# Graph layer, expert layer, graph attention and LSTM over sorted edges

A Trainium2 kernel in raw Bass, and a series of changes to it. Each change is traced through the code, then its result is given.

The kernel sorts 200000 edges into blocks of 128 nodes, then runs a graph layer, an expert layer, a graph attention layer and an LSTM layer, one stage after another. Most stages open their own SBUF tensors and an `nc.Block` in which several of the sync, gpsimd, tensor, scalar and vector engines run separate programs. The edge stages make `TURNS` = 104 turns over items of 128 edge slots, 16 items a turn: gpsimd gathers rows by index in quarters of four items, the vector engine builds one-hot matrices `pick` from `iota` and `LO`, and the tensor engine multiplies them into PSUM banks. Explicit semaphores order the engines, with thresholds computed from the turn and the quarter or pair of items, and some counts start at a seed so that the first turn passes.

## The inputs

The reference program's inputs, by name, type and shape:

~~~text
x: float32 [6250, 256]
src: int32 [200000]
dst: int32 [200000]
edge_weight: float32 [200000]
L0_ffn_Wr: float32 [256, 8]
L0_ffn_br: float32 [8]
L0_ffn_W1: float32 [8, 256, 512]
L0_ffn_b1: float32 [8, 512]
L0_ffn_W2: float32 [8, 512, 256]
L0_ffn_b2: float32 [8, 256]
L0_ffn_gamma: float32 [256]
L0_ffn_beta: float32 [256]
L1_gnn_W: float32 [256, 256]
L1_gnn_b: float32 [256]
L1_gnn_a_src: float32 [4, 64]
L1_gnn_a_dst: float32 [4, 64]
L1_ffn_W_ih: float32 [1024, 256]
L1_ffn_W_hh: float32 [1024, 256]
L1_ffn_b_ih: float32 [1024]
L1_ffn_b_hh: float32 [1024]
L1_ffn_W_lin: float32 [2, 256]
L1_ffn_b_lin: float32 [2]
L1_ffn_fw_att: float32 [1, 256]
L1_ffn_bw_att: float32 [1, 256]
~~~

## The kernel

This version passes the check below. Parts that the changes do not touch are left out, as marked.

~~~python
from contextlib import ExitStack
import concourse.bass as bass
from concourse import mybir
F32 = mybir.dt.float32
BF16 = mybir.dt.bfloat16
I32 = mybir.dt.int32
ALU = mybir.AluOpType
ACT = mybir.ActivationFunctionType
AX = mybir.AxisListType
ds = bass.ds
P = 128
N = 6250
D = 256
E = 200000
NB = -(-N // P)
NP = NB * P
TAIL = N - (NB - 1) * P
GB = 7
NG = NB // GB
GN = GB * P
HEADS = 4
HD = D // HEADS
EP = P
EF = E // P
ER = E - EF * P
EC = EF + 1
U = 16
HU = U // 2
GU = 4
GPT = U // GU
UP = U // 2
NI = -(-((E - NB) // (2 * P) + NB) // UP) * U
TURNS = NI // U
RF = 3
SU = 20
WAYS = 5
BIG = 3.0e38
EPS = 1e-5
NEXP, FF = 8, 512
FC = FF // P
CAP = float(-(-N * 5 // (4 * NEXP)))
LU = 5
CH = 2
def own_wait(eng, g):
    eng.sem_inc(g["waits_carried"][eng.engine.name], 1)
def pair_blocks(nc, g, engine, i, k0, n):
    return nc.values_load_multi_w_load_instructions(
        g["BI"][0:1, ds(i * UP + k0, n)], [engine], min_val=0, max_val=NB,
        skip_runtime_bounds_check_because="a number of blocks counted on the chip, at most NB")[1]
def layer_norm_group(dve, nc, g, rows, out, t, base, i):
    step, mv, root, rstd, tmp = t["step"], t["mv"], t["root"], t["rstd"], t["tmp"]
    n = [0]
# ... lines 53 to 55 left out
    def reads_last():
        dve.wait_ge(step, base + n[0])
    for u in range(GB):
        done(nc.vector.bn_stats(t["stats"][:, u, :], rows(u)))
# ... lines 60 to 78 left out
LN_STEPS = 3 * GB + 6
LN_VE = 2 * GB + 1
def root_group(act, nc, t, base):
    act.wait_ge(t["step"], base + LN_VE)
    nc.scalar.sqrt(t["root"][:, :], t["ve"][:, :]).then_inc(t["rooted"], 1)
def norm_tiles(sb, sem, tag):
    small = {k: sb(f"{tag}_{k}", [P, GB]) for k in ("ve", "root", "rstd", "tmp")}
    return {"rooted": sem(tag + "_rooted"), "step": sem(tag + "_step"), "stats": sb(tag + "_stats", [P, GB, 6]),
            "mv": sb(tag + "_mv", [P, GB, 2])} | small
def transpose_group(pe, nc, src, ident, tps, done):
    for c in range(2):
        for u in range(GB):
            nc.tensor.transpose(tps[2 * c + u // 4][:, (u % 4) * P:(u % 4 + 1) * P],
                                src[:, u, c * P:(c + 1) * P], ident[:, :]).then_inc(done, 1)
def copy_transposed(act, nc, tps, xt, done, base, copied):
    for c in range(2):
        for h, (a, n) in enumerate(((0, 4), (4, GB - 4))):
            act.wait_ge(done, base + c * GB + a + n)
            nc.scalar.copy(xt[:, c, a * P:(a + n) * P], tps[2 * c + h][:, 0:n * P]).then_inc(copied, 1)
def stage_normalise(nc, sb, sem, g):
    made = sem("consts_made")
    with nc.Block() as block:
        @block.gpsimd
        def _(pool):
            pool.memset(g["ident"][:, :], 0.0).then_inc(made, 1)
            pool.iota(g["iota"][:, :], [[1, P]], base=0, channel_multiplier=0, allow_small_or_imprecise_dtypes=True).then_inc(made, 1)
            pool.wait_ge(made, 2)
            pool.affine_select(out=g["ident"][:, :], in_=g["ident"][:, :], compare_op=ALU.not_equal, fill=1.0,
                               base=0, pattern=[[-1, P]], channel_multiplier=1).then_inc(made, 1)
            pool.wait_ge(made, 3)
def stage_places(nc, sb, sem, g):
    g["parts"] = (3, 4, 8, 13, 16, 17, 17)
def stage_scatter(nc, sb, sem, g):
    SH = SU // 2
    per = SU // WAYS
    FULL = EC // SU
    REST = EC - FULL * SU
    PARTS = g["parts"]
    ITS, PARTS = PARTS, len(PARTS)
    START = [sum(ITS[:c]) for c in range(PARTS)]
    W = max(ITS) * SU
    ROOT_AT = 5
    src = sb("src_i", [P, EC], I32)
    hi_i = sb("hi_i", [P, EC], I32)
    hi = sb("hi", [P, EC])
    dst = sb("dst_i", [P, EC], I32)
    ew = sb("ew_in", [P, EC])
    in_all = sb("in_all", [P, EC])
    in_b = sb("in_b", [P, W + REST], I32)
    rank = sb("rank", [P, W + REST])
    pos = sb("pos", [P, W + REST])
    pos_i = sb("pos_i", [P, W + REST], I32)
    col_i = sb("col_i", [P, W + REST], I32)
    upper = sb("upper", [P, P])
    ones = sb("ones_c", [P, P])
    cnt = sb("cnt", [P, NB])
    tot = sb("tot", [P, NB])
# ... lines 136 to 144 left out
    stats = sb("ln0_stats", [P, GB, 6])
    mv = sb("ln0_mv", [P, NB, 2])
    ve, root, rstd, tmp = (sb("ln0_" + k, [P, NB]) for k in ("ve", "root", "rstd", "tmp"))
    yt = sb("ln0_out", [P, GB, D])
    counts_ps = g["ps"][0]
    loaded, x_loaded, cleared, ready, step, counted, summed, s_item, s_bw, placed, staged, normed, rooted, stored = (sem(n) for n in (
        "edges_loaded", "x_loaded", "records_cleared", "sort_consts", "sort_step", "bucket_counted", "bucket_summed", "item_step", "s_bw", "edges_placed",
        "scatter_staged", "ln0_step", "ln0_rooted", "y_stored"))
    pads = g["started"]
    with nc.Block() as block:
        @block.sync
        def _(sp):
            for tile, name in ((src, "src"), (dst, "dst"), (ew, "edge_weight")):
                sp.dma_start(tile[:, 0:EF], g[name][0:EF * P].rearrange("(p c) -> p c", p=P)).then_inc(loaded, 16)
                sp.dma_start(tile[0:ER, EF:EC], g[name][EF * P:E].rearrange("(p c) -> p c", c=1)).then_inc(loaded, 16)
            sp.wait_ge(pads, 1)
            sp.dma_start(g["X"][:, 0:NB - 1, :], g["x"][0:(NB - 1) * P, :].rearrange("(b p) d -> p b d", p=P)).then_inc(x_loaded, 16)
            sp.dma_start(g["X"][0:TAIL, NB - 1, :], g["x"][(NB - 1) * P:N, :]).then_inc(x_loaded, 16)
            with sp.Fori(0, NG) as i:
                sp.wait_ge(normed, i * GB + (2 * NB + 6 + GB))
                sp.dma_start(g["y"][ds(i * GN, GN), :].rearrange("(u p) d -> p u d", p=P), yt[:, :, :]).then_inc(stored, 16)
            sp.wait_ge(stored, 16 * NG + 16)
        @block.gpsimd
        def _(pool):
            pool.iota(item[:, :], [[1, NI]], base=0, channel_multiplier=0, allow_small_or_imprecise_dtypes=True).then_inc(ready, 1)
            pool.memset(ones[:, :], 1.0).then_inc(ready, 1)
            pool.memset(upper[:, :], 1.0).then_inc(ready, 1)
            pool.memset(yt[:, 0, 0:1], 0.0).then_inc(stored, 16)
            pool.wait_ge(ready, 3)
            pool.affine_select(out=upper[:, :], in_=upper[:, :], compare_op=ALU.is_gt, fill=0.0, base=0,
                               pattern=[[1, P]], channel_multiplier=-1).then_inc(ready, 1)
            pool.memset(zero[:, :], 0.0).then_inc(cleared, 1)
            pool.wait_ge(cleared, 1)
            for k in range(WAYS):
                pool.dma_start(g["rec"][k].rearrange("(p r) f -> p (r f)", p=P), zero[:, :]).then_inc(g["scattered"][k], 16)
            with pool.Fori(0, FULL) as i:
                for u in range(SU):
                    h, k, turn = u // SH, u % WAYS, u // WAYS
                    if u % SH == 0:
                        pool.wait_ge(staged, i * 4 + (2 * h + 2))
                    pool.wait_ge(g["scattered"][k], i * (16 * per) + 16 * (1 + turn))
                    own_wait(pool, g)
                    pool.indirect_dma_start(g["rec"][k], bass.IndirectOffsetOnAxis(ap=idx[:, h, u % SH:u % SH + 1], axis=0),
                                            recs[:, h, u % SH, :], None).then_inc(g["scattered"][k], 16)
            pool.wait_ge(staged, FULL * 4 + 2)
            for u in range(REST):
                rows = P if FULL * SU + u < EF else ER
                pool.wait_ge(g["scattered"][u], 16 * (1 + FULL * per))
                own_wait(pool, g)
                pool.indirect_dma_start(g["rec"][u], bass.IndirectOffsetOnAxis(ap=idx[0:rows, 0, u:u + 1], axis=0),
                                        recs[0:rows, 0, u, :], None).then_inc(g["scattered"][u], 16)
            for k in range(WAYS):
                pool.wait_ge(g["scattered"][k], 16 * (1 + FULL * per + (k < REST)))
        @block.tensor
        def _(pe):
            pe.wait_ge(ready, 4)
            pe.wait_ge(counted, NB)
            nc.tensor.matmul(counts_ps[:, 0:NB], upper[:, :], cnt[:, :], start=True, stop=True)
            nc.tensor.matmul(g["ps"][1][:, 0:NB], ones[:, :], cnt[:, :], start=True, stop=True).then_inc(summed, 1)
        @block.scalar
        def _(act):
            def stage_half(i, h):
                nc.scalar.copy(recs[:, h, :, :], g["REC"][:, ds(i * SU + h * SH, SH), :]).then_inc(staged, 1)
                nc.scalar.copy(idx[:, h, :], g["POS"][:, ds(i * SU + h * SH, SH)]).then_inc(staged, 1)
            def restage(t, it):
                for h in range(2):
                    for k in range(WAYS):
                        act.wait_ge(g["scattered"][k], t * (16 * per) + (it - 1) * (16 * per) + 16 * (1 + (h + 1) * per // 2))
                    stage_half(t + it, h)
            for c in range(PARTS):
                act.wait_ge(placed, c + 1)
                if c == 0:
                    stage_half(0, 0)
                    stage_half(0, 1)
                with act.Fori(0, ITS[c] - (c == 0)) as t:
                    restage(t, START[c] + (c == 0))
                if c == ROOT_AT:
                    act.wait_ge(normed, 2 * NB + 1)
                    nc.scalar.sqrt(root[:, :], ve[:, :]).then_inc(rooted, 1)
            for k in range(WAYS):
                act.wait_ge(g["scattered"][k], (FULL - 1) * (16 * per) + 16 * (1 + per // 2))
            nc.scalar.copy(recs[:, 0, 0:REST, :], g["REC"][:, FULL * SU:EC, :]).then_inc(staged, 1)
            nc.scalar.copy(idx[:, 0, 0:REST], g["POS"][:, FULL * SU:EC]).then_inc(staged, 1)
        @block.vector
        def _(dve):
            vec = nc.vector
            n, m = [0], [0]
            def link(ins):
                n[0] += 1
                ins.then_inc(step, 1)
                dve.wait_ge(step, n[0])
            link(vec.memset(src[ER:P, EF:EC], -1))
            link(vec.memset(dst[ER:P, EF:EC], 0))
            link(vec.memset(ew[ER:P, EF:EC], 0.0))
            link(vec.memset(pos[:, :], 0.0))
            vec.memset(g["X"][:, NB - 1:NB + 1, :], 0.0).then_inc(pads, 1)
            dve.wait_ge(loaded, 96)
            link(vec.tensor_single_scalar(hi_i[:, :], src[:, :], 7, ALU.arith_shift_right))
            link(vec.tensor_copy(hi[:, :], hi_i[:, :]))
            dve.wait_ge(ready, 4)
            with dve.Fori(0, NB) as b:
                vec.tensor_scalar(in_all[:, :], hi[:, :], item[:, ds(b, 1)], 0.0, ALU.is_equal, ALU.add,
                                  accum_out=cnt[:, ds(b, 1)]).then_inc(counted, 1)
                dve.wait_ge(counted, b + 1)
            link(vec.tensor_scalar(g["REC"][:, :, 0], src[:, :], 1.0, None, ALU.add))
            link(vec.tensor_copy(g["REC"][:, :, 1], dst[:, :]))
            link(vec.tensor_copy(g["REC"][:, :, 2], ew[:, :]))
            dve.wait_ge(summed, 1)
            link(vec.tensor_copy(tot[:, :], g["ps"][1][:, 0:NB]))
            link(vec.tensor_scalar(tot_i[:, :], tot[:, :], float(2 * P - 1), None, ALU.add))
            link(vec.tensor_single_scalar(tot_i[:, :], tot_i[:, :], 8, ALU.arith_shift_right))
            link(vec.tensor_scalar(nit[:, :], tot_i[:, :], 2.0, None, ALU.mult))
            link(vec.tensor_tensor_scan(cum[:, :], nit[:, :], nit[:, :], 0.0, ALU.add, ALU.bypass))
            link(vec.tensor_tensor(first[:, :], cum[:, :], nit[:, :], ALU.subtract))
            link(vec.tensor_scalar(first[:, :], first[:, :], float(P), -1.0, ALU.mult, ALU.add))
            link(vec.tensor_tensor(off[:, :], first[:, :], counts_ps[:, 0:NB], ALU.add))
            def place(c, a, w):
                base = c * NB * 4
                with dve.Fori(0, NB) as b:
                    vec.tensor_single_scalar(in_b[:, 0:w], hi[:, a:a + w], item[:, ds(b, 1)], ALU.is_equal).then_inc(s_item, 1)
                    dve.wait_ge(s_item, b * 4 + (base + 1))
                    vec.tensor_tensor_scan(rank[:, 0:w], in_b[:, 0:w], in_b[:, 0:w], off[:, ds(b, 1)], ALU.add, ALU.bypass).then_inc(s_item, 1)
                    dve.wait_ge(s_item, b * 4 + (base + 2))
                    own_wait(dve, g)
                    vec.tensor_copy(off[:, ds(b, 1)], rank[:, w - 1:w]).then_inc(s_item, 1)
                    vec.copy_predicated(pos[:, 0:w], in_b[:, 0:w], rank[:, 0:w]).then_inc(s_item, 1)
                    dve.wait_ge(s_item, b * 4 + (base + 4))
                link(vec.tensor_copy(pos_i[:, 0:w], pos[:, 0:w]))
                link(vec.tensor_single_scalar(col_i[:, 0:w], pos_i[:, 0:w], 7, ALU.arith_shift_right))
                link(vec.tensor_single_scalar(pos_i[:, 0:w], pos_i[:, 0:w], P - 1, ALU.bitwise_and))
                vec.scalar_tensor_tensor(out=g["POS"][:, a:a + w], in0=pos_i[:, 0:w], scalar=float(NI), in1=col_i[:, 0:w],
                                         op0=ALU.mult, op1=ALU.add).then_inc(placed, 1)
                dve.wait_ge(placed, c + 1)
            for c in range(PARTS):
                place(c, START[c] * SU, ITS[c] * SU + (REST if c == PARTS - 1 else 0))
            link(vec.memset(g["BW"][:, :], 0.0))
            with dve.Fori(0, NB) as b:
                vec.scalar_tensor_tensor(out=g["BW"][:, :], in0=item[:, :], scalar=cum[:, ds(b, 1)], in1=g["BW"][:, :],
                                         op0=ALU.is_ge, op1=ALU.add).then_inc(s_bw, 1)
                dve.wait_ge(s_bw, b + 1)
            def done(ins):
                m[0] += 1
                ins.then_inc(normed, 1)
# ... lines 288 to 314 left out
def stage_items(nc, sb, sem, g):
    part = [sb(f"rec_part{k}", [P, NI * RF]) for k in range(WAYS)]
    loaded, step = sem("rec_loaded"), sem("items_step")
    with nc.Block() as block:
        @block.sync
        def _(sp):
            for k in range(WAYS):
                sp.dma_start(part[k][:, :], g["rec"][k].rearrange("(p r) f -> p (r f)", p=P)).then_inc(loaded, 16)
        @block.vector
        def _(dve):
            n = [0]
            def link(ins):
                n[0] += 1
                ins.then_inc(step, 1)
                dve.wait_ge(step, n[0])
            dve.wait_ge(loaded, 16 * WAYS)
            for k in range(1, WAYS):
                link(nc.vector.tensor_tensor(part[0][:, :], part[0][:, :], part[k][:, :], ALU.add))
# ... lines 333 to 346 left out
                pool.wait_ge(staged, i * 2 + (q // 2 + 1))
            pool.wait_ge(summed, i * UP + 2 * (q + 1))
            own_wait(pool, g)
            for u in range(q * GU, (q + 1) * GU):
                pool.indirect_dma_start(rows[:, u, :], None, table,
                                        bass.IndirectOffsetOnAxis(ap=idx[:, u // HU, u % HU:u % HU + 1], axis=0)).then_inc(g["got"][q], 16)
def stage_indices(nc, g, idx, i, h, staged):
    nc.scalar.copy(idx[:, h, :], g["DST"][:, ds(i * U + h * HU, HU)]).then_inc(staged, 1)
def one_hots(nc, g, pick, i, u, n):
    return nc.vector.tensor_tensor(pick[:, u:u + n, :], g["iota"][:, :].rearrange("p (a e) -> p a e", a=1).to_broadcast([P, n, P]),
                                   g["LO"][:, ds(i * U + u, n)].rearrange("p (u a) -> p u a", a=1).to_broadcast([P, n, P]), ALU.is_equal)
def stage_aggregate(nc, sb, sem, g):
    idx = sb("ag_idx", [P, 2, HU], I32)
    rows = sb("ag_rows", [P, U, D])
    pick = sb("ag_pick", [P, U, P])
    free = sb("ag_free", [1, 2])
    sums = [g["ps"][k][:, 0:D] for k in range(UP)]
    staged, picked, summed, added = (sem(n) for n in ("ag_staged", "ag_picked", "ag_summed", "ag_added"))
    with nc.Block() as block:
        @block.scalar
        def _(act):
            for h in range(2):
                stage_indices(nc, g, idx, 0, h, staged)
            with act.Fori(0, TURNS) as i:
                for h in range(2):
                    for q in (2 * h, 2 * h + 1):
                        act.wait_ge(g["got"][q], i * (16 * GU) + 16 * GU)
                    stage_indices(nc, g, idx, i + 1, h, staged)
        @block.gpsimd
        def _(pool):
            pool.memset(free[:, 0:1], 0.0).then_inc(summed, UP)
            gather_rows(pool, nc, g, g["y"], rows, idx, staged, summed)
        @block.tensor
        def _(pe):
            with pe.Fori(0, TURNS) as i:
                for k in range(UP):
                    pe.wait_ge(picked, i * UP + (k + 1))
                    pe.wait_ge(added, i * UP + (k + 1))
                    if k % 2 == 0:
                        pe.wait_ge(g["got"][k // 2], i * (16 * GU) + 16 * GU)
                    for u in (2 * k, 2 * k + 1):
                        m = nc.tensor.matmul(sums[k], pick[:, u, :], rows[:, u, :], start=u == 2 * k, stop=u == 2 * k + 1)
                    m.then_inc(summed, 1)
        @block.vector
        def _(dve):
            def picks(i, h):
                dve.wait_ge(summed, i * UP + (h + 1) * (UP // 2))
                for u in range(h * HU, (h + 1) * HU):
                    m = nc.vector.tensor_scalar(pick[:, u, :], g["iota"][:, :], g["LO"][:, ds(i * U + u, 1)], g["EW"][:, ds(i * U + u, 1)],
                                                ALU.is_equal, ALU.mult)
                    if u % 2 == 1:
                        m.then_inc(picked, 1)
            def adds(i, h):
                blocks = pair_blocks(nc, g, mybir.EngineType.DVE, i, h * UP // 2, UP // 2)
# ... lines 401 to 412 left out
def stage_experts(nc, sb, sem, g):
# ... lines 414 to 438 left out
    with nc.Block() as block:
        @block.sync
        def _(sp):
            sp.dma_start(wr[:, :, :], g["L0_ffn_Wr"].rearrange("(c p) e -> p c e", p=P)).then_inc(small, 16)
            sp.dma_start(row["br"][:, :], g["L0_ffn_br"].rearrange("(a e) -> a e", a=1)).then_inc(small, 16)
            sp.dma_start(gam[:, :], g["L0_ffn_gamma"].rearrange("(a e) -> a e", a=1).to_broadcast([P, D])).then_inc(small, 16)
            sp.dma_start(bet[:, :], g["L0_ffn_beta"].rearrange("(a e) -> a e", a=1).to_broadcast([P, D])).then_inc(small, 16)
            sp.wait_ge(picked, 1)
            for k in range(2):
                e = nc.sync.value_load(idx_i[0:1, k:k + 1], min_val=0, max_val=NEXP - 1)
                sp.dma_start(w1[:, k, :, :], g["L0_ffn_W1"][ds(e, 1), :, :].rearrange("a (c p) f -> p (a c) f", p=P)).then_inc(big, 16)
                sp.dma_start(w2[:, k, :, :], g["L0_ffn_W2"][ds(e, 1), :, :].rearrange("a (c p) d -> p (a c) d", p=P)).then_inc(big, 16)
                sp.dma_start(b1[:, k, :], g["L0_ffn_b1T"][:, ds(e, 1), :].rearrange("p a c -> p (a c)")).then_inc(big, 16)
                sp.dma_start(b2[:, k, :], g["L0_ffn_b2"][ds(e, 1), :].to_broadcast([P, D])).then_inc(big, 16)
        @block.gpsimd
        def _(pool):
            pool.memset(ones[:, :], 1.0).then_inc(made, 1)
            pool.memset(onef[:, :], 1.0).then_inc(made, 1)
            pool.iota(row["io"][:, :], [[1, NEXP]], base=0, channel_multiplier=0, allow_small_or_imprecise_dtypes=True).then_inc(made, 1)
            pool.memset(v[:, :, :], 0.0).then_inc(trans, 2 * GB)
            pool.wait_ge(t["step"], NG * LN_STEPS)
            with pool.Fori(0, NG) as i:
                pool.wait_ge(trans, i * (2 * GB) + 2 * GB)
                nc.gpsimd.tensor_copy(v[:, :, :], xn[:, ds(i * GB, GB), :]).then_inc(v_ready, 1)
        @block.tensor
        def _(pe):
# ... lines 465 to 467 left out
            with pe.Fori(1, NB - 1) as b:
                nc.tensor.matmul(ps[0][0:1, 0:D], ones[:, 0:1], xn[:, ds(b, 1), :], start=False, stop=False)
            nc.tensor.matmul(ps[0][0:1, 0:D], ones[0:TAIL, 0:1], xn[0:TAIL, NB - 1, :], start=False, stop=True).then_inc(meant, 1)
            pe.wait_ge(mean_c, 1)
            for c in range(2):
                nc.tensor.matmul(ps[1][:, c:c + 1], mrow[0:1, c * P:(c + 1) * P], onef[0:1, 0:1], start=True, stop=True).then_inc(meanT, 1)
            pe.wait_ge(mcopied, 1)
            pe.wait_ge(small, 64)
# ... lines 476 to 523 left out
            def link(ins):
                n[0] += 1
                ins.then_inc(step, 1)
                dve.wait_ge(step, n[0])
# ... lines 528 to 603 left out
def stage_heads(nc, sb, sem, g):
    W = D + 2 * HEADS
# ... lines 606 to 615 left out
    AHEAD = 4
    STEPS = 3 * GB + 5
    with nc.Block() as block:
        @block.sync
        def _(sp):
            sp.dma_start(w[:, :, 0:D], g["L1_gnn_W_T"].rearrange("(c p) d -> p c d", p=P)).then_inc(loaded, 16)
            for tile, name in ((bias[:, 0:D], "L1_gnn_b"), (a_src[:, :], "L1_gnn_a_src"), (a_dst[:, :], "L1_gnn_a_dst")):
                sp.dma_start(tile, g[name].to_broadcast([P, D])).then_inc(loaded, 16)
            for i in range(NG):
                for u in range(GB):
                    b = i * GB + u
                    sp.wait_ge(evac, b + 1)
                    sp.dma_start(wh_rows(g)[b * P:(b + 1) * P, :], wh[:, u, :]).then_inc(stored[u], 16)
            sp.wait_ge(scored, NB)
            sp.dma_start(g["ad"].rearrange("(b p) h -> p b h", p=P), g["AS"][:, 0:NB, HEADS:2 * HEADS]).then_inc(ad_stored, 16)
            sp.wait_ge(ad_stored, 16)
            for u in range(GB):
                sp.wait_ge(stored[u], 16 * NG)
# ... lines 634 to 658 left out
        def _(act):
            for i in range(NG):
                act.wait_ge(step, i * STEPS + 2 * GB + 1)
                nc.scalar.sqrt(root[:, :], ve[:, :]).then_inc(rooted, 1)
                if i >= 2:
                    act.wait_ge(whole, (i - 1) * GB)
                for c in range(2):
                    for h, (a, n) in enumerate(((0, 4), (4, GB - 4))):
                        act.wait_ge(turned, 4 * i + 2 * c + h + 1)
                        nc.scalar.copy(xt[:, i % 2, c, a * P:(a + n) * P], ps[2 * c + h][:, 0:n * P]).then_inc(copied, 1)
        @block.vector
        def _(dve):
# ... lines 671 to 675 left out
            def link(ins):
                done(ins)
                dve.wait_ge(step, n[0])
            def evacuate(i, us):
                for u in us:
                    b = i * GB + u
                    dve.wait_ge(whole, b + 1)
                    if i > 0:
                        dve.wait_ge(stored[u], 16 * i)
                    vec.tensor_tensor(wh[:, u, :], ps[4 + b % 4][:, 0:D], bias[:, 0:D], ALU.add).then_inc(evac, 1)
                    vec.tensor_tensor(g["AS"][:, b, :], ps[4 + b % 4][:, D:W], bias[:, D:W], ALU.add).then_inc(scored, 1)
            def normalise(i, between):
                for u in range(GB):
# ... lines 689 to 709 left out
            normalise(0, lambda k: None)
            dve.wait_ge(loaded, 64)
            heads = lambda t: t.rearrange("p (h d) -> p h d", h=HEADS)
            rows = (w[:, 0, :], w[:, 1, :], bias[:, :])
# ... lines 714 to 717 left out
            for r, row in enumerate(rows):
                for k in range(2):
                    vec.tensor_reduce(row[:, D + k * HEADS:D + (k + 1) * HEADS], heads(prod[:, 2 * r + k, :]), AX.X, ALU.add).then_inc(folded, 1)
            dve.wait_ge(folded, 6)
            for i in range(NG - 1):
# ... lines 723 to 725 left out
def stage_maxima(nc, sb, sem, g):
# ... lines 727 to 739 left out
    VH = 1
    NBK = 4
    with nc.Block() as block:
        @block.gpsimd
        def _(pool):
            pool.memset(free[:, 0:1], 0.0).then_inc(summed, UP)
            gather_rows(pool, nc, g, g["ad"], adr, idx, staged, summed)
        @block.scalar
        def _(act):
# ... lines 749 to 751 left out
            with act.Fori(0, TURNS) as i:
                for q in range(GPT):
                    u0 = q * GU
                    act.wait_ge(g["got"][q], i * (16 * GU) + (got0 + 16 * GU))
                    if q % 2 == 1:
                        stage_indices(nc, g, idx, i + 1, q // 2, staged)
                    nc.scalar.copy(g["ADE"][:, ds(i * U + u0, GU), :], adr[:, u0:u0 + GU, :]).then_inc(kept, 1)
                    act.wait_ge(summed, i * UP + 2 * (q + 1))
                    for u in range(u0, u0 + GU):
                        for k in range(VH, HEADS):
                            m = nc.scalar.activation(diag[:, u, k, :], g["ident"][:, :], ACT.Copy, scale=adr[:, u, k:k + 1])
                    m.then_inc(crossed, 1)
                    act.wait_ge(picked, i * GPT + (q + 1))
                    nc.scalar.activation(pen[:, u0:u0 + GU, :].rearrange("p u s -> p (u s)"), pick[:, u0:u0 + GU, :].rearrange("p u s -> p (u s)"),
                                         ACT.Copy, scale=BIG, bias=-BIG).then_inc(penned, 1)
        @block.tensor
        def _(pe):
            pe.wait_ge(consts, 3)
            with pe.Fori(0, TURNS) as i:
                for k in range(UP):
                    pe.wait_ge(reduced, i * UP + (k + 1))
                    if k % 2 == 0:
                        pe.wait_ge(penned, i * GPT + (k // 2 + 1))
                    for u in (2 * k, 2 * k + 1):
                        nc.tensor.matmul(ps[u % 8][:, :], pen[:, u, :], ident4[:, :, :].rearrange("p h e -> p (h e)"), start=True, stop=False)
                    if k % 2 == 0:
                        pe.wait_ge(diag_v, i * GPT + (k // 2 + 1))
                        pe.wait_ge(crossed, i * GPT + (k // 2 + 1))
                    for u in (2 * k, 2 * k + 1):
                        m = nc.tensor.matmul(ps[u % 8][:, :], pick[:, u, :], diag[:, u, :, :].rearrange("p h e -> p (h e)"),
                                             start=False, stop=True)
                    m.then_inc(summed, 1)
        @block.vector
        def _(dve):
# ... lines 786 to 789 left out
            c.then_inc(consts, 1)
            vec.memset(free[:, 1:2], 0.0).then_inc(reduced, NBK)
            vec.memset(g["ADE"][:, NI:NI + U, :], 0.0).then_inc(consts, 1)
            dve.wait_ge(consts, 3)
            def prepare(i, q):
                u0 = q * GU
                dve.wait_ge(summed, i * UP + 2 * (q + 1))
                one_hots(nc, g, pick, i, u0, GU).then_inc(picked, 1)
                dve.wait_ge(g["got"][q], i * (16 * GU) + (got0 + 16 * GU))
                vec.tensor_tensor(diag[:, u0:u0 + GU, 0:VH, :],
                                  g["ident"][:, :].rearrange("p (a b e) -> p a b e", a=1, b=1).to_broadcast([P, GU, VH, P]),
                                  adr[:, u0:u0 + GU, 0:VH].rearrange("p u (h a) -> p u h a", a=1).to_broadcast([P, GU, VH, P]), ALU.mult).then_inc(diag_v, 1)
            def reduce(i, k):
                dve.wait_ge(summed, i * UP + (UP + k + 1))
                vec.tensor_reduce(best[:, k, :], g["banks"][:, 2 * k % 8:2 * k % 8 + 2, :].rearrange("p u (h e) -> p h u e", h=HEADS), AX.XY, ALU.max).then_inc(reduced, 1)
            def merge(i, k, b):
                dve.wait_ge(reduced, i * UP + (NBK + k + 1))
                dve.wait_ge(stepped, i * UP + (k + 1))
                mb = mx[:, ds(b, 1), :].rearrange("p a h -> p (a h)")
                vec.tensor_tensor(mb, mb, best[:, k, :], ALU.max).then_inc(stepped, 1)
            def finish(i, q, blocks):
# ... lines 811 to 822 left out
            for q in range(GPT):
                if q < GPT - 1:
                    prepare(TURNS - 1, q + 1)
                finish(TURNS - 1, q, blocks[2 * q:2 * q + 2])
            dve.wait_ge(stepped, NI // 2 + 1)
            vec.tensor_tensor(mx[:, :, :], mx[:, :, :], g["AS"][:, :, 0:HEADS], ALU.add).then_inc(stepped, 1)
            dve.wait_ge(stepped, NI // 2 + 2)
            vec.scalar_tensor_tensor(out=g["AS"][:, :, HEADS:2 * HEADS], in0=mx[:, :, :], scalar=0.2, in1=mx[:, :, :],
                                     op0=ALU.mult, op1=ALU.max).then_inc(stepped, 1)
def stage_attend(nc, sb, sem, g):
    W = D + HEADS
# ... lines 834 to 845 left out
    HP = UP // 2
# ... lines 847 to 850 left out
    with nc.Block() as block:
        @block.gpsimd
        def _(pool):
            pool.memset(free[:, 0:1], 0.0).then_inc(summed, UP)
            gather_rows(pool, nc, g, wh_rows(g), rows, idx, staged, summed)
        @block.scalar
        def _(act):
# ... lines 858 to 869 left out
            with act.Fori(0, TURNS) as i:
                for h in range(2):
                    turn(*after(i, h))
                    for q in (2 * h, 2 * h + 1):
                        act.wait_ge(g["got"][q], i * (16 * GU) + (got0 + 16 * GU))
                    stage_indices(nc, g, idx, i + 1, h, staged)
                    exponentials(*after(i, h))
        @block.tensor
        def _(pe):
            def turns(i, h, q):
                pe.wait_ge(picked, i * GPT + (2 * h + q + 1))
                for k in range(GU):
                    m = nc.tensor.transpose(tp[q][:, k * P:(k + 1) * P], pick[:, h * HU + q * GU + k, :], g["ident"][:, :])
# ... lines 883 to 905 left out
                        if k == 0:
                            turns(*after(i, h), 1)
                        if k == 1:
                            scores(*after(i, h))
                    turns(i + 1, h, 0)
        @block.vector
        def _(dve):
            vec = nc.vector
            def picks(i, q):
                one_hots(nc, g, pick, i, q * GU, GU).then_inc(picked, 1)
            def softmax(i, h):
                e = ea[h][:, 0:HU * 2 * HEADS].rearrange("p (u k) -> p u k", u=HU)
                zz = z[:, h, :, :]
                dve.wait_ge(ea_done, i * 2 + (h + 1))
                vec.tensor_tensor(zz, e[:, :, 0:HEADS], g["ADE"][:, ds(i * U + h * HU, HU), :], ALU.add).then_inc(soft, 1)
                dve.wait_ge(soft, i * 8 + (4 * h + 1))
                vec.scalar_tensor_tensor(out=zz, in0=zz, scalar=0.2, in1=zz, op0=ALU.mult, op1=ALU.max).then_inc(soft, 1)
                dve.wait_ge(soft, i * 8 + (4 * h + 2))
                vec.tensor_tensor(zz, zz, e[:, :, HEADS:2 * HEADS], ALU.subtract).then_inc(soft, 1)
                dve.wait_ge(soft, i * 8 + (4 * h + 3))
                vec.tensor_scalar(zz, zz, 0.0, None, ALU.min).then_inc(soft, 1)
            def messages(i, h, q):
                dve.wait_ge(exped, i * 2 + (h + 1))
                dve.wait_ge(g["got"][2 * h + q], i * (16 * GU) + (got0 + 16 * GU))
                m = msg[:, h, q * GU:(q + 1) * GU, :, :].rearrange("p u h d -> p (u h) d")
                vec.tensor_tensor(m[:, :, 0:HD], rows[:, h * HU + q * GU:h * HU + (q + 1) * GU, :].rearrange("p u (h d) -> p (u h) d", h=HEADS),
                                  m[:, :, HD:HD + 1].to_broadcast([P, GU * HEADS, HD]), ALU.mult).then_inc(messaged, 1)
            def adds(i, h, q, blocks):
                for k in (2 * q, 2 * q + 1):
# ... lines 935 to 960 left out
def stage_project(nc, sb, sem, g):
# ... lines 962 to 973 left out
    Q = 2 * GB
    AHEAD = 9
    STEP0, STEPS = 4, 7 * GB + 5
    with nc.Block() as block:
        @block.sync
        def _(sp):
            sp.dma_start(w[:, :, :], g["L1_ffn_W_ihT"].rearrange("(c p) n -> p c n", p=P)).then_inc(loaded, 16)
            sp.dma_start(b_ih[:, :], g["L1_ffn_b_ihP"].to_broadcast([P, 4 * D])).then_inc(loaded, 16)
            sp.dma_start(b_hh, g["L1_ffn_b_hhP"].to_broadcast([P, 4 * D])).then_inc(loaded, 16)
            for i in range(NG):
                for u in range(GB):
                    sp.wait_ge(evac, i * Q + 2 * (u + 1))
                    sp.dma_start(g["xp"][(i * GB + u) * P:(i * GB + u + 1) * P, :], out[:, u, :]).then_inc(stored[u], 16)
            for u in range(GB):
                sp.wait_ge(stored[u], 16 * NG)
# ... lines 989 to 1012 left out
        def _(act):
            for i in range(NG):
                act.wait_ge(step, STEP0 + i * STEPS + 6 * GB + 1)
                nc.scalar.sqrt(root[:, :], ve[:, :]).then_inc(rooted, 1)
                if i >= 2:
                    act.wait_ge(whole, (i - 1) * Q)
                for c in range(2):
                    for h, (a, n) in enumerate(((0, 4), (4, GB - 4))):
                        act.wait_ge(turned, 4 * i + 2 * c + h + 1)
                        nc.scalar.copy(xt[:, i % 2, c, a * P:(a + n) * P], ps[2 * c + h][:, 0:n * P]).then_inc(copied, 1)
        @block.vector
        def _(dve):
# ... lines 1025 to 1029 left out
            def link(ins):
                done(ins)
                dve.wait_ge(step, n[0])
            dve.wait_ge(loaded, 16 * 3)
            link(vec.tensor_tensor(b_ih[:, :], b_ih[:, :], b_hh, ALU.add))
            for row in (w[:, 0, :], w[:, 1, :], b_ih[:, :]):
# ... lines 1036 to 1088 left out
def stage_lstm(nc, sb, sem, g):
    R = 8
# ... lines 1091 to 1095 left out
    SC = 5
# ... lines 1097 to 1107 left out
    PER = CH * LU
    with nc.Block() as block:
        @block.sync
        def _(sp):
            sp.dma_start(w[:, :, :, :].rearrange("p c j n -> p c (j n)"), g["L1_ffn_W_hhT"]).then_inc(w_loaded, 16)
            sp.wait_ge(zeroed, 1)
            def load(b, rows):
                sp.dma_start(xp[0:LU * R, b, :], rows.rearrange("u (r n) -> (u r) n", r=R)).then_inc(xp_in[b], 16)
            for b in range(2):
                load(b, g["xp"][b * LU:(b + 1) * LU, :])
            with sp.Fori(0, N // (2 * LU) - 1) as i:
                for b in range(2):
                    sp.wait_ge(xp_used, i * 2 + (b + 1))
                    load(b, g["xp"][ds((i * 2 + (b + 2)) * LU, LU), :])
        @block.gpsimd
        def _(pool):
            pool.memset(free[:, :], 0.0).then_inc(kept, 2)
            pool.wait_ge(zeroed, 5)
            with pool.Fori(0, N // PER) as i:
                for k in range(PER):
                    pool.wait_ge(f_act, i * PER + (k + 1))
                    nc.gpsimd.tensor_tensor(d1[:, 2:2 * SC:SC], tf[:, :], c_now, ALU.mult).then_inc(scan_in, 1)
# ... lines 1130 to 1163 left out
        def _(act):
            act.wait_ge(zeroed, 5)
            nc.scalar.activation(tc[:, :], ht[:, 0, :, 1], ACT.Tanh)
            with act.Fori(0, N // PER) as i:
                for k in range(PER):
                    act.wait_ge(turned, i * (3 * PER) + (3 * k + 1))
                    nc.scalar.activation(tf[:, :], tf_cols[:, 0:33:32], ACT.Tanh).then_inc(f_act, 1)
                    act.wait_ge(turned, i * (3 * PER) + (3 * k + 2))
                    nc.scalar.activation(d[:, :, 2:3 + SC:SC], ti_cols[:, :].rearrange("p (c m) -> p m c", c=2)[:, 0:2, :], ACT.Tanh).then_inc(scan_in, 1)
                    act.wait_ge(turned, i * (3 * PER) + (3 * k + 3))
                    nc.scalar.activation(to[:, :], to_cols[:, 1:34:32], ACT.Tanh)
                    act.wait_ge(scanned, i * PER + (k + 2))
                    nc.scalar.activation(tc[:, :], c_now, ACT.Tanh).then_inc(tc_ready, 1)
                    nc.scalar.copy(d1[:, 3:2 * SC:SC], c_now)
                    if k % LU == LU - 1:
                        v = k % (2 * LU) - (LU - 1)
                        act.wait_ge(h_ready, i * PER + (k + 2))
                        nc.scalar.copy(g["HIST"][:, :, ds(i * PER + (k - LU + 1), LU)], ht[:, v:v + LU, :, 1].rearrange("p u c -> p c u")).then_inc(kept, 1)
# ... lines 1182 to 1236 left out
        def _(sp):
            sp.dma_start(wl[:, :, :], g["L1_ffn_W_linT"]).then_inc(loaded, 16)
            sp.dma_start(bl[:, :], g["L1_ffn_b_lin"].to_broadcast([P, 2])).then_inc(loaded, 16)
            sp.dma_start(fw[:, :], g["L1_ffn_fw_attT"]).then_inc(loaded, 16)
            sp.dma_start(bw[:, :], g["L1_ffn_bw_attT"]).then_inc(loaded, 16)
            for q in range(NG):
                sp.wait_ge(added, min(NB, (q + 1) * GB))
                a, b = q * GB, min((q + 1) * GB, NB - 1)
                sp.dma_start(g["out"][a * P:b * P, :].rearrange("(b p) d -> p b d", p=P), g["X"][:, a:b, :]).then_inc(stored, 16)
            sp.dma_start(g["out"][(NB - 1) * P:N, :], g["X"][0:TAIL, NB - 1, :]).then_inc(stored, 16)
            sp.wait_ge(stored, 16 * (NG + 1))
        @block.tensor
        def _(pe):
            pe.wait_ge(ready, 4)
            for q, (a, n) in enumerate(chunks):
                if q >= 2:
                    pe.wait_ge(compared, 2 * (q - 1))
                for l in range(2):
                    for c in range(2):
                        m = nc.tensor.matmul(ps[2 * (q % 2) + l][:, 0:n], wl[:, c, l:l + 1].to_broadcast([P, P]), hist[:, c, a:a + n],
                                             start=c == 0, stop=c == 1)
                m.then_inc(logits, 1)
            pe.wait_ge(step, 2 * 4)
            for b in range(NB):
                rows = P if b < NB - 1 else TAIL
                if b >= 4:
                    pe.wait_ge(added, b - 3)
                for c in range(2):
                    m = nc.tensor.transpose(ps[4 + b % 4][0:rows, c * P:(c + 1) * P], hist[:, c, b * P:b * P + rows], g["ident"][:, :])
                m.then_inc(turned, 1)
        @block.scalar
        def _(act):
            for c in range(2):
                act.wait_ge(totalled, c + 1)
                nc.scalar.activation(inc[:, :], inc[:, :], ACT.Identity, scale=diff[:, c:c + 1], bias=last[:, c:c + 1]).then_inc(scaled, 1)
# ... lines 1272 to 1275 left out
            def link(ins):
                n[0] += 1
                ins.then_inc(step, 1)
                dve.wait_ge(step, n[0])
# ... lines 1280 to 1307 left out
_INS = ["x", "src", "dst", "edge_weight", "L0_ffn_Wr", "L0_ffn_br", "L0_ffn_W1", "L0_ffn_b1T", "L0_ffn_W2", "L0_ffn_b2",
# ... lines 1309 to 1337 left out
def build(nc, ins, out):
    with ExitStack() as ctx:
        g = dict(ins)
        sem = lambda name: ctx.enter_context(nc.semaphore(name))
        keep = lambda name, shape, dt=F32: ctx.enter_context(nc.sbuf_tensor(name, shape, dt))
        g["banks"] = ctx.enter_context(nc.psum_tensor("banks", [P, 8, 512], F32))
        g["ps"] = [g["banks"][:, k, :] for k in range(8)]
        g["y"] = nc.dram_tensor("y_table", (NP, D), F32, kind="Internal").ap()
        g["rec"] = [nc.dram_tensor(f"rec_table{k}", (P * NI, RF), F32, kind="Internal").ap() for k in range(WAYS)]
        g["wh"] = nc.dram_tensor("wh_table", (NP, D + HEADS), F32, kind="Internal").ap()
        g["ad"] = nc.dram_tensor("alpha_dst_table", (NP, HEADS), F32, kind="Internal").ap()
        g["xp"] = nc.dram_tensor("projections", (NP, 4 * D), F32, kind="Internal").ap()
# ... lines 1350 to 1357 left out
        def stage(f):
            with ExitStack() as own:
                f(nc, lambda name, shape, dt=F32: own.enter_context(nc.sbuf_tensor(name, shape, dt)), sem, g)
        stage(stage_normalise)
        with ExitStack() as items:
            kept = lambda name, shape, dt=F32: items.enter_context(nc.sbuf_tensor(name, shape, dt))
            g["BW"] = kept("item_block", [P, NI])
            g["BI"] = kept("pair_block", [1, NI // 2 + UP], I32)
            with ExitStack() as recs:
                g["REC"] = recs.enter_context(nc.sbuf_tensor("records", [EP, EC, RF], F32))
                g["POS"] = recs.enter_context(nc.sbuf_tensor("places", [EP, EC], I32))
# ... lines 1369 to 1379 left out
            with ExitStack() as scores:
                g["ADE"] = scores.enter_context(nc.sbuf_tensor("item_alpha_dst", [P, NI + U, HEADS], F32))
# ... lines 1382 to 1387 left out
def kernel(**inputs):
# ... lines 1389 to 1392 left out
    aps = {k: nc.dram_tensor("in_" + k, a.shape, mybir.dt.from_np(a.dtype), kind="ExternalInput").ap() for k, a in arrays.items()}
    out = nc.dram_tensor("out", (N, D), F32, kind="ExternalOutput").ap()
# ... lines 1395 to 1398 left out
~~~

## The check

Each version is built for the chip and then run in the instruction-level simulator with its race detector on. The run must end, and the outputs must be finite and agree with the reference within bounds. A version can fail by a data race (a PSUM bank conflict among them), a semaphore race, a deadlock, NaN or inf, wrong values, a read of memory that it has not written, or a refusal by the build. The simulator fills memory that was never written with NaN and refuses most reads of bytes that still belong to an earlier tile.

## Change 1, to the kernel above

~~~diff
--- before.py
+++ after.py
@@ -912,7 +912,9 @@
         def _(dve):
             vec = nc.vector
             def picks(i, q):
-                one_hots(nc, g, pick, i, q * GU, GU).then_inc(picked, 1)
+                for u in range(q * GU, (q + 1) * GU):
+                    m = vec.tensor_scalar(pick[:, u, :], g["iota"][:, :], g["LO"][:, ds(i * U + u, 1)], None, ALU.is_equal)
+                m.then_inc(picked, 1)
             def softmax(i, h):
                 e = ea[h][:, 0:HU * 2 * HEADS].rearrange("p (u k) -> p u k", u=HU)
                 zz = z[:, h, :, :]
~~~

In `stage_attend`, `picks` now builds the one-hots with one `tensor_scalar` per item, four per quarter, in place of the single broadcast call through `one_hots`. Two things are to be checked: whether the one `picked` increment, attached to the fourth instruction, covers all four slices of `pick`, and whether each `LO` column at `i * U + u` lands in the `pick` slice of the same item.

The loop issues four `tensor_scalar` on the vector engine, and `m.then_inc(picked, 1)` stands after it, so `picked` rises by one per quarter, `GPT` = 4 per turn. The reader `turns` waits for `i * GPT + (2 * h + q + 1)` and transposes `pick[:, h * HU + q * GU + k, :]` for four values of `k`. With `HU` = 8 and `GU` = 4 these are exactly the slices of quarter 2h + q. The Trainium skill's page "VectorE: DVE Perf Modes" describes one streaming eight-stage pipeline, and the engine's queue is strict FIFO. The first three slices leave that pipeline ahead of the fourth, so the one increment covers all four. The passing kernel relies on the same order in `picks` of `stage_aggregate`, where one `picked` increment follows two `tensor_scalar`.

A single `u` selects both the column `ds(i * U + u, 1)` and the slice `pick[:, u, :]`. For `q` = 1, columns 16i + 4 to 16i + 7 go to slices 4 to 7. `iota` holds 0 to 127 along each row, so `ALU.is_equal` against the one-column scalar writes a 1 where that partition's `LO` points and 0 elsewhere. Each slice is the one-hot of its own item.

Verdict: it passes the check.

Result: the version passed the check.

## Change 2, to the kernel above

~~~diff
--- before.py
+++ after.py
@@ -353,8 +353,9 @@
 def stage_indices(nc, g, idx, i, h, staged):
     nc.scalar.copy(idx[:, h, :], g["DST"][:, ds(i * U + h * HU, HU)]).then_inc(staged, 1)
 def one_hots(nc, g, pick, i, u, n):
-    return nc.vector.tensor_tensor(pick[:, u:u + n, :], g["iota"][:, :].rearrange("p (a e) -> p a e", a=1).to_broadcast([P, n, P]),
-                                   g["LO"][:, ds(i * U + u, n)].rearrange("p (u a) -> p u a", a=1).to_broadcast([P, n, P]), ALU.is_equal)
+    for v in range(u, u + n):
+        m = nc.vector.tensor_scalar(pick[:, v, :], g["iota"][:, :], g["LO"][:, ds(i * U + v, 1)], None, ALU.is_equal)
+    return m
 def stage_aggregate(nc, sb, sem, g):
     idx = sb("ag_idx", [P, 2, HU], I32)
     rows = sb("ag_rows", [P, U, D])
@@ -796,9 +797,10 @@
                 dve.wait_ge(summed, i * UP + 2 * (q + 1))
                 one_hots(nc, g, pick, i, u0, GU).then_inc(picked, 1)
                 dve.wait_ge(g["got"][q], i * (16 * GU) + (got0 + 16 * GU))
-                vec.tensor_tensor(diag[:, u0:u0 + GU, 0:VH, :],
-                                  g["ident"][:, :].rearrange("p (a b e) -> p a b e", a=1, b=1).to_broadcast([P, GU, VH, P]),
-                                  adr[:, u0:u0 + GU, 0:VH].rearrange("p u (h a) -> p u h a", a=1).to_broadcast([P, GU, VH, P]), ALU.mult).then_inc(diag_v, 1)
+                for u in range(u0, u0 + GU):
+                    for k in range(VH):
+                        m = vec.tensor_scalar(diag[:, u, k, :], g["ident"][:, :], adr[:, u, k:k + 1], None, ALU.mult)
+                m.then_inc(diag_v, 1)
             def reduce(i, k):
                 dve.wait_ge(summed, i * UP + (UP + k + 1))
                 vec.tensor_reduce(best[:, k, :], g["banks"][:, 2 * k % 8:2 * k % 8 + 2, :].rearrange("p u (h e) -> p h u e", h=HEADS), AX.XY, ALU.max).then_inc(reduced, 1)
~~~

The broadcast instructions in `one_hots` and in `prepare` of `stage_maxima` become loops of `tensor_scalar`, each taking a one-column scalar from `LO` or `adr`. Two things are to be checked: whether the single `picked` and `diag_v` increments on the last instruction of each loop cover every slice of `pick` and `diag`, and whether `adr` has landed and `diag` is free when the loop runs.

`one_hots` writes slices `u` to `u + 3` and returns the last instruction; the `diag` loop writes four items with `VH` = 1, so only head 0. Each last instruction carries one increment, four per turn. The scalar engine waits for `picked` at `i * GPT + (q + 1)`, and the tensor engine for `diag_v` at `i * GPT + (k // 2 + 1)`, before using quarter `k // 2`. The vector queue is strict FIFO into one pipeline, so the last instruction's completion implies the other three. Heads 1 to 3 of `diag` come from the scalar engine under `crossed`.

Four gathers add 16 each to `got[q]`, and `prepare` waits for `got0 + 16 * GU` in turn 0 and 64 more each turn. The full count means landed data, as the Trainium skill's page "DMA: Bandwidth & Descriptors" states, so `adr` is there. For reuse, `summed` is seeded with `UP` = 8 and gains one per pair. Waiting for `i * UP + 2 * (q + 1)` means that pairs 2q and 2q + 1 of turn i - 1 have finished, the only matmuls reading those four `diag` slices.

Verdict: it passes the check.

Result: the version passed the check.

## Change 3, to the kernel above

~~~diff
--- before.py
+++ after.py
@@ -353,8 +353,9 @@
 def stage_indices(nc, g, idx, i, h, staged):
     nc.scalar.copy(idx[:, h, :], g["DST"][:, ds(i * U + h * HU, HU)]).then_inc(staged, 1)
 def one_hots(nc, g, pick, i, u, n):
-    return nc.vector.tensor_tensor(pick[:, u:u + n, :], g["iota"][:, :].rearrange("p (a e) -> p a e", a=1).to_broadcast([P, n, P]),
-                                   g["LO"][:, ds(i * U + u, n)].rearrange("p (u a) -> p u a", a=1).to_broadcast([P, n, P]), ALU.is_equal)
+    for v in range(u, u + n):
+        m = nc.vector.tensor_scalar(pick[:, v, :], g["iota"][:, :], g["LO"][:, ds(i * U + v, 1)], None, ALU.is_equal)
+    return m
 def stage_aggregate(nc, sb, sem, g):
     idx = sb("ag_idx", [P, 2, HU], I32)
     rows = sb("ag_rows", [P, U, D])
~~~

`one_hots` now issues one `tensor_scalar` per item with a column of `LO` as its scalar, and returns the last instruction instead of a single broadcast `tensor_tensor`. Two things are to be checked: whether the `picked` increment its callers attach to that returned instruction covers all `n` slices of `pick`, and whether earlier readers of every one of those slices have finished before the loop's first write.

Both callers pass `n` = `GU` = 4 and start at `q * GU`, so the loop writes slices 4q to 4q + 3, each from its column `i * U + v`. `return m` hands back the instruction for slice 4q + 3, and `picked` gains 4 per turn. The Trainium skill's page "PSUM — Partial Sum Buffer" states that the vector queue is strict FIFO and that an increment attached to an engine instruction fires on its completion. The other three slices went through the same pipeline earlier, so the increment covers all four.

In `stage_maxima`, `prepare` first runs `dve.wait_ge(summed, i * UP + 2 * (q + 1))`. `summed` is seeded with 8 and gains one per pair, so pairs 2q and 2q + 1 of turn i - 1 are done, the matmuls of items 4q to 4q + 3. Those matmuls waited for `penned`, so the scalar engine's read of `pick` is over too. In `stage_attend` the call is all that `picks` does: waits ahead of it in the vector queue precede the loop's first write, and the loop touches only the quarter's four slices.

Verdict: it passes the check.

Result: the version passed the check.
